# A change to a kernel

A Trainium2 kernel in raw Bass. Each change is traced through the code before it is run; then its result is given, and at the end why.

## The inputs

The reference program's inputs, by name, type and shape:

~~~text
x: float32 [4, 512, 128]
ctx_1024: float32 [4, 32, 128]
L0_xattn_Wq: float32 [128, 128]
L0_xattn_Wk: float32 [128, 128]
L0_xattn_Wv: float32 [128, 128]
L0_xattn_gru_wih: float32 [384, 128]
L0_xattn_gru_whh: float32 [384, 128]
L0_xattn_gru_bih: float32 [384]
L0_xattn_gru_bhh: float32 [384]
L0_xattn_slot_norm_w: float32 [128]
L0_xattn_input_norm_w: float32 [128]
L0_ffn_Wg: float32 [128, 8]
L0_ffn_W1: float32 [8, 128, 512]
L0_ffn_W2: float32 [8, 512, 128]
~~~

## The kernel

This version passes the check below. Parts that the changes do not touch are left out, as marked.

~~~python
import concourse.bass as bass
from concourse import mybir
from contextlib import ExitStack
def slot_attention_and_switch_ffn(
    nc: bass.Bass,
    x: bass.AP,
    ctx_in: bass.AP,
    Wq: bass.AP,
    Wk: bass.AP,
    Wv: bass.AP,
    wih: bass.AP,
    whh: bass.AP,
# ... lines 13 to 20 left out
):
# ... lines 22 to 26 left out
    AX = mybir.AxisListType.X
    P = 128
    B, N, D = x.shape
    M = ctx_in.shape[1]
    G3 = wih.shape[0]
    E = Wg.shape[1]
    H = W1.shape[2]
    CAP = N // E
    NG = 2
    BG = B // NG
    C = N // P
    CG = BG * C
    J = H // P
    NP = E // 2
    KG = BG * M
    NH = N // 2
    HS = [(hf, i) for hf in range(2) for i in range(BG)]
    SQ = 32
    NB = NH // SQ
    ITERS = 3
    HALVES = ITERS * NG
    EPS_RMS = 1e-6
# ... lines 49 to 55 stand in the diff
        def sb(name, shape, dt=f32):
            return ctx.enter_context(nc.sbuf_tensor(name, shape, dt))
        def sem(name):
            return ctx.enter_context(nc.semaphore(name))
        def sems(name, n):
            return [sem(f"{name}{i}") for i in range(n)]
        x_tok = sb("x_tok", [P, B * C, D])
        xn_tok = sb("xn_tok", [P, B * C, D])
        xT = sb("xT", [P, B, N])
        h = sb("h", [P, B, N])
        h2 = sb("h2", [P, B, N])
        Wq_t = sb("Wq_t", [P, D])
# ... lines 68 to 75 left out
        Wg_c = sb("Wg_c", [P, E])
# ... lines 77 to 82 left out
        VW = [sb(f"VW{b}", [P, G3]) for b in range(B)]
        W1_t = sb("W1_t", [P, E, H])
        W2_t = sb("W2_t", [P, E, J, D])
# ... lines 86 to 88 left out
        mean_w = sb("mean_w", [P, M])
        fold = sb("fold", [P, P])
        tri = sb("tri", [P, P], bf16)
# ... lines 92 to 98 stand in the diff
        rstd = sb("rstd", [P, B * C])
        gelu_one = sb("gelu_one", [P, 1])
        nmr = sb("nmr", [P, B * C])
        ssq = sb("ssq", [P, 1])
        rho_c = sb("rho_c", [P, 1])
        mse = [sb(f"mse{g}", [P, NB]) for g in range(NG)]
        rho = [sb(f"rho{g}", [P, NB]) for g in range(NG)]
        rhoT = [sb(f"rhoT{g}", [P, NH]) for g in range(NG)]
        sc = [sb(f"sc{g}", [P, NH]) for g in range(NG)]
        smax = [sb(f"smax{g}", [P, 1]) for g in range(NG)]
        nmax = [sb(f"nmax{g}", [P, 1]) for g in range(NG)]
# ... lines 110 to 127 left out
        lg = sb("lg", [P, B * C, E])
        lmax = sb("lmax", [P, B * C])
        lex = sb("lex", [P, B * C, E])
        lsum = sb("lsum", [P, B * C])
        gate = sb("gate", [P, B * C])
        first = sb("first", [P, B * C, E])
        fmax = sb("fmax", [P, B * C])
        mask = sb("mask", [P, B * C, E], bf16)
        mpos = sb("mpos", [P, B * C, E])
# ... lines 137 to 139 left out
        slot = sb("slot", [P, B * C])
        slot_r = sb("slot_r", [P, B * C], f32r)
        x_hi = sb("x_hi", [P, B * C, D], f32r)
        x_lo = sb("x_lo", [P, B * C, D], f32r)
        disp = sb("disp", [P, 2, C, N], f32r)
        comb = [sb(f"comb{k}", [P, B, N], f32r) for k in range(2)]
        y_hi = sb("y_hi", [P, 2, B, D], f32r)
        y_lo = sb("y_lo", [P, 2, B, D], f32r)
# ... lines 148 to 154 stand in the diff
        res = h
        ps = ctx.enter_context(nc.psum_tensor("ps", [P, 8, N], f32))
        bank = [ps[:, i, :] for i in range(8)]
        gate_bank = [ps[:, 2 * i:2 * i + 2, :] for i in range(BG)]
        RV = [a[:, :, 0:NH] for a in gate_bank]
        HV = [a[:, :, NH:N] for a in gate_bank]
# ... lines 161 to 169 stand in the diff
        vw_bank = [bank[1], bank[6], bank[5], bank[0]]
# ... lines 171 to 177 stand in the diff
        bn_set = sem("bn_set")
        w1_in, w2_in = sem("w1_ld"), sem("w2_ld")
        out_done = sem("out_done")
        pool_set, dve_set, fold_set = (sem(n) for n in ("pool_set", "dve_set", "fold_set"))
        xstat, xmv, xrstd, xnorm, xnT, hinit, xTp, xTc = (
            sem(n) for n in ("xstat", "xmv", "xrstd", "xnorm", "xnT", "hinit", "xTp", "xTc"))
        cssq, crho, cnorm, wtr, wtr_c, kv_p, kv_c, m_p, m_c, vw_p, vw_c, hb_set = (
            sem(n) for n in ("cssq", "crho", "cnorm", "wtr", "wtr_c", "kv_p", "kv_c", "m_p", "m_c", "vw_p", "vw_c", "hb_set"))
        names = ["h_ready", "sq", "ms", "msT", "mse", "rho", "rhoT", "smax", "nmax", "exp", "einv",
# ... lines 187 to 199 stand in the diff
        def halves(a):
            return a.rearrange("p (f n) -> p f n", f=2)
        @block.sync
        def _(sp):
            def load_x(b):
                sp.dma_start(x_tok[:, b * C:(b + 1) * C, :],
# ... lines 206 to 208 left out
            sp.dma_start(Wq_t[:, :], Wq).then_inc(wq_in, 16)
            sp.dma_start(whh_t[:, :, :], whh.rearrange("(a p) d -> p a d", p=P)).then_inc(whh_in, 16)
            sp.dma_start(bias_rows[0:3, :], bih.rearrange("(a d) -> a d", d=D)).then_inc(bias_in, 16)
            sp.dma_start(bias_rows[3:6, :], bhh.rearrange("(a d) -> a d", d=D)).then_inc(bias_in, 16)
            sp.dma_start(Wg_t[:, :], Wg).then_inc(wg_in, 16)
            sp.dma_start(wih_t[:, :, :], wih.rearrange("(a p) d -> p a d", p=P)).then_inc(wih_in, 16)
            load_x(2)
            load_x(3)
            sp.wait_ge(bn_set, 1)
            for k in range(2):
                sp.dma_start(bn_rows[k * M:k * M + 1, :],
                             bhh[2 * D:G3].rearrange("(a d) -> a d", d=D)).then_inc(bn_in, 16)
            sp.wait_ge(wih_in, 16)
# ... lines 222 to 228 stand in the diff
        @block.gpsimd
        def _(pool):
            nc.gpsimd.memset(ident[:, :], 0.0).then_inc(pool_set, 1)
            nc.gpsimd.memset(tri[:, :], 1.0).then_inc(pool_set, 1)
            pool.wait_ge(pool_set, 2)
            nc.gpsimd.affine_select(out=ident[:, :], in_=ident[:, :], compare_op=ALU.not_equal, fill=1.0,
                                    base=0, pattern=[[-1, P]], channel_multiplier=1).then_inc(pool_set, 1)
            nc.gpsimd.affine_select(out=tri[:, :], in_=tri[:, :], compare_op=ALU.is_gt, fill=0.0,
                                    base=0, pattern=[[1, P]], channel_multiplier=-1).then_inc(pool_set, 1)
            nc.gpsimd.iota(slot_iota[:, :], [[1, N]], base=0, channel_multiplier=0,
# ... lines 239 to 245 stand in the diff
            nc.gpsimd.tensor_scalar(rho_c[:, :], ssq[:, :], 1.0 / D, EPS_RMS, ALU.mult, ALU.add).then_inc(crho, 1)
            pool.wait_ge(crho, 1)
            nc.gpsimd.tensor_tensor(rho_c[:, :], rho_c[:, :], mhalf[:, 0:1], ALU.pow).then_inc(crho, 1)
            def x_rstd(b):
                cs = slice(b * C, (b + 1) * C)
                pool.wait_ge(xmv, (b + 1) * C)
                nc.gpsimd.tensor_scalar(rstd[:, cs], mv[:, cs, 1], 1.0, EPS_LN, ALU.mult, ALU.add).then_inc(xrstd, 1)
                pool.wait_ge(xrstd, 2 * b + 1)
                nc.gpsimd.tensor_tensor(rstd[:, cs], rstd[:, cs], mhalf[:, 0:C], ALU.pow).then_inc(xrstd, 1)
# ... lines 255 to 270 left out
            def z_scale(g, i, t):
                s, b, k = S[g], batch(g, i), BG * t + i + 1
                pool.wait_ge(s["tz"], k)
                nc.gpsimd.tensor_scalar(d_b[:, b, :], z_b[:, b, :], 0.5, 0.5, ALU.mult, ALU.add).then_inc(s["z"], 1)
            def z_times(g, i, t):
                s, b, k = S[g], batch(g, i), BG * t + i + 1
                pool.wait_ge(s["z"], k)
                nc.gpsimd.tensor_tensor(d_b[:, b, :], d_b[:, b, :], h[:, b, :], ALU.mult).then_inc(s["zh"], 1)
            def x2_rstd(b):
                cs = slice(b * C, (b + 1) * C)
                pool.wait_ge(x2mv, (b + 1) * C)
# ... lines 282 to 299 stand in the diff
            for half in range(HALVES - 1):
                t, g = divmod(half, NG)
                ot, og = divmod(half + 1, NG)
# ... lines 303 to 306 left out
                z_times(g, 1, t)
            t, g = ITERS - 1, NG - 1
            z_scale(g, 0, t)
# ... lines 310 to 323 stand in the diff
            act.dma_start(norm_rows[0:1, :], slot_w.rearrange("(a d) -> a d", d=D)).then_inc(norms_in, 16)
            act.dma_start(norm_rows[1:2, :], input_w.rearrange("(a d) -> a d", d=D)).then_inc(norms_in, 16)
            act.dma_start(Wk_t[:, :], Wk).then_inc(wkv_in, 16)
            act.dma_start(Wv_t[:, :], Wv).then_inc(wkv_in, 16)
            act.wait_ge(pool_set, 4)
            nc.scalar.activation(ident_r[:, :], ident[:, :], ACT.Copy)
            def x_out(b):
                act.wait_ge(xTp, b + 1)
                nc.scalar.activation(xT[:, b, :], (x_bank[b] if b < 2 else late_x_bank[b - 2])[:, :],
                                     ACT.Copy).then_inc(xTc, 1)
# ... lines 334 to 367 left out
            def reset(g, i, t):
                s, b, k = S[g], batch(g, i), BG * t + i + 1
                act.wait_ge(s["rh"], k)
                nc.scalar.activation(halves(r_b[:, b, :]), RV[i], ACT.Tanh, bias=half_b[:, 0:1],
                                     scale=0.5).then_inc(s["tr"], 1)
            def update(g, i, t):
                s, b, k = S[g], batch(g, i), BG * t + i + 1
                act.wait_ge(s["zp"], k)
                nc.scalar.activation(halves(z_b[:, b, :]), ZV[i], ACT.Tanh, bias=half_b[:, 1:2],
                                     scale=0.5).then_inc(s["tz"], 1)
            def candidate(g, i, t):
                s, b, k = S[g], batch(g, i), BG * t + i + 1
                act.wait_ge(s["xn"], k)
                nc.scalar.activation(halves(n_b[:, b, :]), HV[i], ACT.Tanh, bias=cols[:, 2:3]).then_inc(s["n"], 1)
            def x2_out(b):
                cs = slice(b * C, (b + 1) * C)
                act.wait_ge(x2P, b + 1)
                nc.scalar.activation(x2_tok[:, cs, :], back2_bank[b][:, :].rearrange("p (c d) -> p c d", d=D),
                                     ACT.Copy).then_inc(x2c, 1)
            def x2_norm(b):
                act.wait_ge(x2nm, b + 1)
                for c in range(b * C, (b + 1) * C):
                    nc.scalar.activation(xln[:, c, :], x2_tok[:, c, :], ACT.Identity, bias=nmr[:, c:c + 1],
# ... lines 391 to 404 stand in the diff
                                     ACT.Copy).then_inc(xeC, 1)
            def rows_out(b):
                act.wait_ge(srP, b + 1)
                nc.scalar.activation(srow[:, b, :], row_bank[b][:, :], ACT.Copy).then_inc(srC, 1)
            def gelu_table():
                act.wait_ge(dve_set, 3)
                nc.scalar.activation(gelu_one[:, :], mhalf[:, 0:1], ACT.Gelu_apprx_tanh)
# ... lines 412 to 424 left out
            for half in range(HALVES - 1):
# ... lines 426 to 431 left out
                candidate(g, 0, t)
                candidate(g, 1, t)
                exps(og, ot)
                if t + 1 < ITERS:
                    square(g, 0, t + 1)
                    square(g, 1, t + 1)
            t, g = ITERS - 1, NG - 1
            reset(g, 0, t)
            reset(g, 1, t)
# ... lines 441 to 498 stand in the diff
            v.memset(mean_w[:, :], 1.0 / D).then_inc(dve_set, 1)
            v.memset(ones_b[:, :], 1.0).then_inc(dve_set, 1)
            v.memset(mhalf[:, :], -0.5).then_inc(dve_set, 1)
# ... lines 502 to 504 left out
            v.tensor_scalar(center[:, :], ident[:, :], -1.0 / D, None, ALU.add).then_inc(dve_set, 1)
            dve.wait_ge(ctx_in_s, 16)
            v.tensor_tensor_reduce(out=ctx_sq[:, :], in0=ctx_t[:, :], in1=ctx_t[:, :], scale=1.0, scalar=0.0,
                                   op0=ALU.mult, op1=ALU.add, accum_out=ssq[:, 0:1]).then_inc(cssq, 1)
# ... lines 509 to 594 left out
            def weigh_n(g, i, t):
                s, b, k = S[g], batch(g, i), BG * t + i + 1
                dve.wait_ge(s["tz"], k)
                dve.wait_ge(s["n"], k)
                v.scalar_tensor_tensor(out=n_b[:, b, :], in0=z_b[:, b, :], scalar=-1.0, in1=n_b[:, b, :],
                                       op0=ALU.add, op1=ALU.mult).then_inc(s["c"], 1)
# ... lines 601 to 606 left out
            def final_x(b):
                g, i = b // BG, b % BG
                dve.wait_ge(xTc, b + 1)
                dve.wait_ge(S[g]["h_ready"], BG * ITERS + i + 1)
                v.tensor_tensor(xT[:, b, :], xT[:, b, :], h[:, b, :], ALU.add).then_inc(x2T, 1)
# ... lines 612 to 616 left out
            def half_bn():
# ... lines 618 to 620 left out
                v.scalar_tensor_tensor(out=bn_half[M:2 * M, :], in0=bn_rows[M:2 * M, :], scalar=0.5,
                                       in1=bn_half[M:2 * M, :].bitcast(f32), op0=ALU.mult,
                                       op1=ALU.subtract).then_inc(bn_set, 1)
            def x2_stats(b):
                dve.wait_ge(x2c, b + 1)
                for c in range(b * C, (b + 1) * C):
                    v.bn_stats(stats[:, c, :], x2_tok[:, c, :]).then_inc(x2st, 1)
                for c in range(b * C, (b + 1) * C):
                    dve.wait_ge(x2st, c + 1)
                    v.bn_aggr(mv[:, c, :], stats[:, c, :]).then_inc(x2mv, 1)
            def x2_shift(b):
                cs = slice(b * C, (b + 1) * C)
# ... lines 633 to 643 stand in the diff
                v.tensor_tensor(x_lo[:, cs, :], xln[:, cs, :], x_hi[:, cs, :].bitcast(f32),
# ... lines 645 to 694 stand in the diff
            x_stats(2)
            x_stats(3)
            spread_rho(0, 0)
# ... lines 698 to 706 left out
            for half in range(HALVES - 1):
# ... lines 708 to 714 left out
                weigh_n(g, 0, t)
                weigh_n(g, 1, t)
# ... lines 717 to 720 left out
                spread_inv(og, ot)
                attention(og, ot)
                if t + 1 < ITERS:
# ... lines 724 to 790 stand in the diff
            tr = nc.tensor.transpose
            pe.wait_ge(pool_set, 4)
            def x_T(b):
# ... lines 794 to 796 left out
                to = x_bank[b] if b < 2 else late_x_bank[b - 2]
                for c in range(C):
                    last = tr(to[:, c * P:(c + 1) * P], x_tok[:, b * C + c, :], ident[:, :])
                last.then_inc(xTp, 1)
            def norm_T(b):
# ... lines 802 to 808 left out
                for c in range(C):
                    last = tr(x_bank[b][:, c * P:(c + 1) * P], xn_tok[:, b * C + c, :], ident[:, :])
# ... lines 811 to 891 left out
            def slots_n(g, i, t):
                s, b = S[g], batch(g, i)
                for hf in range(2):
                    mm(HV[i][:, hf, :], bn_half[:, :], one_r[:, :].broadcast_to([P, NH]), start=False, stop=False,
                       skip_group_check=True)
                for hf in range(2):
                    last = mm(HV[i][:, hf, :], whhT[:, 2 * P:3 * P], h[:, b, hf * NH:(hf + 1) * NH], start=False,
                              stop=False, skip_group_check=True)
                last.then_inc(s["hn"], 1)
            def slots_z(g, i, t):
# ... lines 902 to 913 left out
                for hf in range(2):
                    mm(ZV[i][:, hf, :], whhT[:, P:2 * P], h[:, b, hf * NH:(hf + 1) * NH], start=True, stop=False,
                       skip_group_check=True)
            def attn_gate(g, i, gate, to):
                b = batch(g, i)
                for hf in range(2):
                    p = hf * KG + i * M
                    last = mm(to[:, hf, :], VW[b][p:p + M, gate * P:(gate + 1) * P], attn[g][p:p + M, :],
                              start=False, stop=True, skip_group_check=True)
                return last
            def attn_r(g, t):
                pe.wait_ge(S[g]["attn"], t + 1)
                for i in range(BG):
                    attn_gate(g, i, 0, RV[i]).then_inc(S[g]["rh"], 1)
            def attn_z(g, t):
                for i in range(BG):
                    attn_gate(g, i, 1, ZV[i]).then_inc(S[g]["zp"], 1)
            def attn_n(g, t):
                pe.wait_ge(S[g]["q"], BG * (t + 1))
# ... lines 933 to 985 stand in the diff
            pe.wait_ge(m_c, 3)
            pe.wait_ge(kv_c, 2)
            def wih_T():
                pe.wait_ge(wih_in, 16)
                for a in range(3):
                    last = tr(bank[2][:, a * P:(a + 1) * P], wih_t[:, a, :], ident[:, :])
                last.then_inc(wtr, 1)
# ... lines 993 to 1017 left out
            for half in range(HALVES - 1):
# ... lines 1019 to 1031 left out
                if t + 1 < ITERS:
                    scores(g, t + 1)
                    mean_squares(g, t + 1)
            t, g = ITERS - 1, NG - 1
            attn_r(g, t)
            slots_z(g, 0, t)
            attn_z(g, t)
            attn_n(g, t)
            x2_back(0)
# ... lines 1041 to 1119 stand in the diff
def kernel(**inputs):
    import numpy as _np
    import concourse.bacc as _bacc
# ... lines 1123 to 1135 left out
~~~

## The check

Each version is built for the chip and then run in the instruction-level simulator with its race detector on. The run must end, and the outputs must be finite and agree with the reference within bounds. A version can fail by a data race, a semaphore race, a deadlock, NaN or inf, wrong values, a read of memory that it has not written, or a refusal by the build. The simulator fills memory that was never written with NaN and refuses most reads of bytes that still belong to an earlier tile.

## Change 1, to the kernel above

~~~diff
--- before.py
+++ after.py
@@ -49,7 +49,7 @@
     EPS_ATT = 1e-6
     EPS_LN = 1e-5
     SCALE = float(D) ** -0.5
-    DVE_HOT = [4, 4, 3, 3]
+    STEPS = NG * NP
     DROPPED = 1024.0
     ctx = ExitStack()
     with ctx:
@@ -92,7 +92,7 @@
         ones_b = sb("ones_b", [P, P], bf16)
         slot_iota = sb("slot_iota", [P, N])
         pair_iota = sb("pair_iota", [P, NP])
-        rev = sb("rev", [P, C, E])
+        rev = sb("rev", [P, CG, E])
         mhalf = sb("mhalf", [P, B * C])
         stats = sb("stats", [P, B * C, 6])
         mv = sb("mv", [P, B * C, 2])
@@ -148,7 +148,7 @@
         x2_tok = xn_tok
         xln = x_tok
         srow = q_b
-        hid = [a[:, :, :].rearrange("p b n -> p (b n)").rearrange("p (e j s) -> p e j s", e=2, j=J)
+        hid = [a[:, 0:BG, :].rearrange("p b n -> p (b n)").rearrange("p (e j s) -> p e j s", e=2, j=J)
                for a in (r_b, z_b)]
         xe = h2[:, :, :].rearrange("p b n -> p (b n)").rearrange("p (e b c) -> p e b c", e=E, b=B)
         oT = d_b
@@ -161,9 +161,10 @@
         ZV = [ps[:, 2 * (BG + i):2 * (BG + i) + 2, 0:NH] for i in range(BG)]
         sc_ps, ms_ps = bank[4][:, NH:N], bank[5][:, NH:N]
         sum_ps, den_ps = bank[6][:, NH:NH + 1], bank[7][:, NH:N]
-        tok_bank = [bank[0], bank[1], bank[4], bank[5]]
-        back2_bank = [bank[4], bank[5], bank[6], bank[7]]
-        row_bank = [bank[0], bank[1], bank[4], bank[5]]
+        acc_bank = [bank[4], bank[5]]
+        back2_bank = [bank[4], bank[5], bank[0], bank[1]]
+        choice_bank = [bank[6], bank[0]]
+        row_bank = [bank[4], bank[5], bank[0], bank[1]]
         disp_bank = [bank[2], bank[3], bank[0], bank[1]]
         x_bank = [bank[6], bank[7], bank[2], bank[3]]
         late_x_bank = [bank[1], bank[0]]
@@ -171,7 +172,7 @@
         VW_ORDER = [0, 3, 1, 2]
         hid_bank = [bank[2], bank[3]]
         y_bank = [bank[6], bank[7]]
-        back_bank = [bank[2], bank[3], bank[6], bank[7]]
+        back_bank = [bank[0], bank[1], bank[2], bank[3]]
         x_in = sems("x_in", B)
         ctx_in_s, wkv_in, wq_in, wih_in, whh_in = (sem(n) for n in ("ctx_ld", "wkv_ld", "wq_ld", "wih_ld", "whh_ld"))
         norms_in, bias_in, bn_in, wg_in = sem("norms_ld"), sem("bias_ld"), sem("bn_ld"), sem("wg_ld")
@@ -187,13 +188,13 @@
                  "den", "denT", "denc", "deni", "rdT", "attn", "omax", "fmx", "fold",
                  "rh", "xn", "zp", "tr", "hn", "q", "tz", "z", "zh", "n", "c"]
         S = [{k: sem(f"{k}_{'AB'[g]}") for k in names} for g in range(NG)]
-        x2T, x2P, x2st, x2mv, x2rs, x2nm, x2ln, x2lv, x2c, xhi, xlo, xlv = (
-            sem(n) for n in ("x2T", "x2P", "x2st", "x2mv", "x2rs", "x2nm", "x2ln", "x2lv", "x2c", "xhi", "xlo", "xlv"))
-        lgP, lmx, dl, gl, lx, ls, gt, fi, fm, mk, posP, pl, dspP = (
-            sem(n) for n in ("lgP", "lmx", "dl", "gl", "lx", "ls", "gt", "fi", "fm", "mk", "posP", "pl", "dspP"))
-        dsp, xeP, xeC, srP, srC, cmb, hidP, hidC, yP, yh, yl, accP, oTs, backP, go, fin = (
+        x2T, x2P, x2st, x2mv, x2rs, x2nm, x2ln, x2c, xhi, xlv = (
+            sem(n) for n in ("x2T", "x2P", "x2st", "x2mv", "x2rs", "x2nm", "x2ln", "x2c", "xhi", "xlv"))
+        lgP, lmx, dl, gl, lx, ls, gt, fi, fm, mk, posP, pl = (
+            sem(n) for n in ("lgP", "lmx", "dl", "gl", "lx", "ls", "gt", "fi", "fm", "mk", "posP", "pl"))
+        dsp, xeP, xeC, srP, srC, cmb, hidP, hidC, yP, yh, yl, accP, accD, oTs, backP, go, fin = (
             sem(n) for n in ("dsp", "xeP", "xeC", "srP", "srC", "cmb", "hidP", "hidC", "yP", "yh", "yl",
-                             "accP", "oTs", "backP", "go", "fin"))
+                             "accP", "accD", "oTs", "backP", "go", "fin"))
         block = ctx.enter_context(nc.Block())
         def batch(g, i):
             return BG * g + i
@@ -222,7 +223,7 @@
             sp.dma_start(W1_t[:, :, :], W1.rearrange("e d h -> d e h")).then_inc(w1_in, 16)
             sp.dma_start(W2_t[:, :, :, :], W2.rearrange("e (j p) d -> p e j d", p=P)).then_inc(w2_in, 16)
             for b in range(B):
-                sp.wait_ge(fin, (C, 2 * C, 2 * C + 1, 2 * C + 2)[b])
+                sp.wait_ge(fin, (C, 2 * C, 3 * C, 3 * C + 1)[b])
                 sp.dma_start(out[b].rearrange("(c p) d -> p c d", p=P),
                              res[:, b, :].rearrange("p (c d) -> p c d", d=D)).then_inc(out_done, 16)
             sp.wait_ge(out_done, 16 * B)
@@ -239,7 +240,7 @@
                            allow_small_or_imprecise_dtypes=True).then_inc(pool_set, 1)
             nc.gpsimd.iota(pair_iota[:, :], [[P, NP]], base=0, channel_multiplier=1,
                            allow_small_or_imprecise_dtypes=True).then_inc(pool_set, 1)
-            nc.gpsimd.iota(rev[:, :, :], [[0, C], [-1, E]], base=E, channel_multiplier=0,
+            nc.gpsimd.iota(rev[:, :, :], [[0, CG], [-1, E]], base=E, channel_multiplier=0,
                            allow_small_or_imprecise_dtypes=True).then_inc(pool_set, 1)
             pool.wait_ge(dve_set, 3)
             pool.wait_ge(cssq, 1)
@@ -282,18 +283,6 @@
                 nc.gpsimd.tensor_scalar(rstd[:, cs], mv[:, cs, 1], 1.0, EPS_LN, ALU.mult, ALU.add).then_inc(x2rs, 1)
                 pool.wait_ge(x2rs, 2 * b + 1)
                 nc.gpsimd.tensor_tensor(rstd[:, cs], rstd[:, cs], mhalf[:, 0:C], ALU.pow).then_inc(x2rs, 1)
-            def dispatch_hot(b):
-                pool.wait_ge(pl, 6 * b + 5)
-                if b >= 2:
-                    pool.wait_ge(xeP, b - 1)
-                for c in range(DVE_HOT[b], C):
-                    nc.gpsimd.tensor_scalar(disp[:, b % 2, c, :], slot_iota[:, :], slot[:, b * C + c:b * C + c + 1],
-                                            None, ALU.is_equal).then_inc(dspP, 1)
-            def x_low(b):
-                cs = slice(b * C, (b + 1) * C)
-                pool.wait_ge(xhi, b + 1)
-                nc.gpsimd.tensor_tensor(x_lo[:, cs, :], xln[:, cs, :], x_hi[:, cs, :].bitcast(f32),
-                                        ALU.subtract).then_inc(xlo, 1)
             rho_step(0, 0)
             x_rstd(2)
             x_rstd(3)
@@ -310,14 +299,8 @@
             z_times(g, 0, t)
             z_scale(g, 1, t)
             z_times(g, 1, t)
-            x2_rstd(0)
-            x2_rstd(1)
-            x_low(0)
-            x_low(1)
-            x2_rstd(2)
-            x2_rstd(3)
-            dispatch_hot(2)
-            dispatch_hot(3)
+            for b in range(B):
+                x2_rstd(b)
         @block.scalar
         def _(act):
             act.dma_start(ctx_t[:, :], ctx_in.rearrange("b m d -> (b m) d")).then_inc(ctx_in_s, 16)
@@ -391,14 +374,12 @@
                                          scale=rstd[:, c:c + 1]).then_inc(x2ln, 1)
             def x_high(b):
                 cs = slice(b * C, (b + 1) * C)
-                if b < 2:
-                    act.wait_ge(x2ln, (b + 1) * C)
-                else:
-                    act.wait_ge(x2lv, (b - 1) * C)
+                act.wait_ge(x2ln, (b + 1) * C)
                 nc.scalar.activation(x_hi[:, cs, :], xln[:, cs, :], ACT.Copy).then_inc(xhi, 1)
-            def gate_exp():
-                act.wait_ge(gl, 1)
-                nc.scalar.activation(lex[:, :, :], lg[:, :, :], ACT.Exp).then_inc(lx, 1)
+            def gate_exp(g):
+                cs = slice(g * CG, (g + 1) * CG)
+                act.wait_ge(gl, g + 1)
+                nc.scalar.activation(lex[:, cs, :], lg[:, cs, :], ACT.Exp).then_inc(lx, 1)
             def dispatched_out(b):
                 act.wait_ge(xeP, b + 1)
                 nc.scalar.activation(xe[:, :, b, :], disp_bank[b][:, :].rearrange("p (e c) -> p e c", c=CAP),
@@ -441,58 +422,73 @@
             update(g, 0, t)
             update(g, 1, t)
             candidate(g, 0, t)
+            candidate(g, 1, t)
             x2_out(0)
-            candidate(g, 1, t)
             x2_out(1)
             x2_norm(0)
             x_high(0)
             x2_norm(1)
             x_high(1)
-            x2_out(2)
+            gate_exp(0)
+            gelu_table()
+            dispatched_out(0)
+            dispatched_out(1)
+            def gelu(s):
+                if s == 1:
+                    act.wait_ge(S[1]["zh"], BG * ITERS)
+                if s >= 2:
+                    act.wait_ge(yP, s - 1)
+                for e in range(2):
+                    act.wait_ge(hidP, 2 * s + e + 1)
+                    nc.scalar.activation(hid[s % 2][:, e, :, :],
+                                         hid_bank[e][:, :].rearrange("p (j s) -> p j s", j=J),
+                                         ACT.Gelu_apprx_tanh).then_inc(hidC, 1)
+            def y_high(s):
+                act.wait_ge(yP, s + 1)
+                if s >= 2:
+                    act.wait_ge(accP, s - 1)
+                nc.scalar.activation(y_hi[:, s % 2, 0:BG, :],
+                                     y_bank[s % 2][:, 0:BG * D].rearrange("p (b d) -> p b d", d=D),
+                                     ACT.Copy).then_inc(yh, 1)
+            def summed_out(b):
+                act.wait_ge(accD, b + 1)
+                nc.scalar.activation(oT[:, b, :], acc_bank[b % BG][:, :], ACT.Copy).then_inc(oTs, 1)
+            gelu(0)
             rows_out(0)
             rows_out(1)
+            x2_out(2)
             x2_out(3)
+            gelu(1)
+            y_high(0)
+            x2_norm(2)
+            gelu(2)
             x_high(2)
+            x2_norm(3)
             x_high(3)
-            dispatched_out(0)
-            dispatched_out(1)
+            y_high(1)
+            gelu(3)
+            dispatched_out(2)
+            y_high(2)
+            dispatched_out(3)
+            y_high(3)
             rows_out(2)
-            gate_exp()
-            dispatched_out(2)
-            gelu_table()
-            dispatched_out(3)
             rows_out(3)
-            def gelu(k):
-                for e in range(2):
-                    for half in range(2):
-                        n = (2 * k + e) * 2 + half
-                        act.wait_ge(hidP, n + 1)
-                        dst = hid[k % 2][:, e, 2 * half:2 * half + 2, :]
-                        if k >= 2:
-                            act.wait_ge(yP, k - 1)
-                        nc.scalar.activation(dst, hid_bank[half][:, :].rearrange("p (a s) -> p a s", s=B * CAP),
-                                             ACT.Gelu_apprx_tanh).then_inc(hidC, 1)
-            def y_high(k):
-                act.wait_ge(yP, k + 1)
-                if k >= 2:
-                    act.wait_ge(accP, k - 1)
-                nc.scalar.activation(y_hi[:, k % 2, :, :], y_bank[k % 2][:, :].rearrange("p (b d) -> p b d", d=D),
-                                     ACT.Copy).then_inc(yh, 1)
-            gelu(0)
-            for k in range(NP):
-                if k + 1 < NP:
-                    gelu(k + 1)
-                y_high(k)
-            for b in range(B):
-                act.wait_ge(accP, NP - 1 + b + 1)
-                nc.scalar.activation(oT[:, b, :], tok_bank[b][:, :], ACT.Copy).then_inc(oTs, 1)
-            act.wait_ge(gt, 1)
-            for b in range(2, B):
-                act.wait_ge(backP, b + 1)
-                for c in range(C):
-                    n = b * C + c
-                    nc.scalar.activation(oT[:, b, c * P:(c + 1) * P], back_bank[b][:, c * P:(c + 1) * P], ACT.Copy,
-                                         scale=gate[:, n:n + 1]).then_inc(go, 1)
+            gelu(4)
+            summed_out(0)
+            summed_out(1)
+            for s in range(NP, STEPS):
+                if s + 1 < STEPS:
+                    gelu(s + 1)
+                else:
+                    gate_exp(1)
+                y_high(s)
+            summed_out(2)
+            act.wait_ge(gt, 2)
+            act.wait_ge(backP, B)
+            for c in range(C):
+                n = (B - 1) * C + c
+                nc.scalar.activation(oT[:, B - 1, c * P:(c + 1) * P], back_bank[B - 1][:, c * P:(c + 1) * P],
+                                     ACT.Copy, scale=gate[:, n:n + 1]).then_inc(go, 1)
         @block.vector
         def _(dve):
             v = nc.vector
@@ -633,11 +629,6 @@
                 dve.wait_ge(x2rs, 2 * b + 2)
                 v.scalar_tensor_tensor(out=nmr[:, cs], in0=mv[:, cs, 0], scalar=-1.0, in1=rstd[:, cs],
                                        op0=ALU.mult, op1=ALU.mult).then_inc(x2nm, 1)
-            def x2_norm(b):
-                dve.wait_ge(x2rs, 2 * b + 2)
-                for c in range(b * C, (b + 1) * C):
-                    v.tensor_scalar(xln[:, c, :], x2_tok[:, c, :], mv[:, c, 0:1], rstd[:, c:c + 1],
-                                    ALU.subtract, ALU.mult).then_inc(x2lv, 1)
             def x_low(b):
                 cs = slice(b * C, (b + 1) * C)
                 dve.wait_ge(xhi, b + 1)
@@ -645,50 +636,52 @@
                                 ALU.subtract).then_inc(xlv, 1)
             def wide(a, cs):
                 return a[:, cs].unsqueeze(2).broadcast_to([P, cs.stop - cs.start, E])
-            def choose(b):
-                cs = slice(b * C, (b + 1) * C)
-                logits = back2_bank[b][:, 0:C * E].rearrange("p (c e) -> p c e", e=E)
-                dve.wait_ge(lgP, b + 1)
-                v.reduce_max(lmax[:, cs], logits, AX).then_inc(lmx, 1)
-                dve.wait_ge(lmx, b + 1)
-                v.tensor_tensor(lg[:, cs, :], logits, wide(lmax, cs), ALU.subtract).then_inc(dl, 1)
-                dve.wait_ge(dl, b + 1)
+            def choices(g):
+                return choice_bank[g][:, 0:CG * E].rearrange("p (c e) -> p c e", e=E)
+            def choose(g):
+                cs = slice(g * CG, (g + 1) * CG)
+                dve.wait_ge(lgP, BG * (g + 1))
+                v.reduce_max(lmax[:, cs], choices(g), AX).then_inc(lmx, 1)
+                dve.wait_ge(lmx, g + 1)
+                v.tensor_tensor(lg[:, cs, :], choices(g), wide(lmax, cs), ALU.subtract).then_inc(dl, 1)
+                dve.wait_ge(dl, g + 1)
                 v.scalar_tensor_tensor(out=first[:, cs, :], in0=lg[:, cs, :], scalar=0.0, in1=rev[:, :, :],
                                        op0=ALU.is_ge, op1=ALU.mult).then_inc(fi, 1)
-                dve.wait_ge(fi, b + 1)
+                dve.wait_ge(fi, g + 1)
                 v.reduce_max(fmax[:, cs], first[:, cs, :], AX).then_inc(fm, 1)
-                dve.wait_ge(fm, b + 1)
+                dve.wait_ge(fm, g + 1)
                 v.tensor_tensor(mask[:, cs, :], first[:, cs, :], wide(fmax, cs), ALU.is_equal).then_inc(mk, 1)
-            def place(b):
-                cs = slice(b * C, (b + 1) * C)
-                dve.wait_ge(posP, b + 1)
-                v.tensor_tensor(mpos[:, cs, :], back2_bank[b][:, 0:C * E].rearrange("p (c e) -> p c e", e=E),
-                                mask[:, cs, :], ALU.mult).then_inc(pl, 1)
-                dve.wait_ge(pl, 6 * b + 1)
+            def place(g):
+                cs = slice(g * CG, (g + 1) * CG)
+                dve.wait_ge(posP, g + 1)
+                v.tensor_tensor(mpos[:, cs, :], choices(g), mask[:, cs, :], ALU.mult).then_inc(pl, 1)
+                dve.wait_ge(pl, 6 * g + 1)
                 v.reduce_sum(posr[:, cs], mpos[:, cs, :], AX).then_inc(pl, 1)
-                dve.wait_ge(pl, 6 * b + 2)
+                dve.wait_ge(pl, 6 * g + 2)
                 v.tensor_scalar(over[:, cs], posr[:, cs], float(CAP), DROPPED, ALU.is_ge, ALU.mult).then_inc(pl, 1)
                 v.scalar_tensor_tensor(out=slot0[:, cs], in0=fmax[:, cs], scalar=-float(CAP), in1=posr[:, cs],
                                        op0=ALU.mult, op1=ALU.add).then_inc(pl, 1)
-                dve.wait_ge(pl, 6 * b + 4)
+                dve.wait_ge(pl, 6 * g + 4)
                 v.scalar_tensor_tensor(out=slot[:, cs], in0=slot0[:, cs], scalar=float(CAP * E), in1=over[:, cs],
                                        op0=ALU.add, op1=ALU.add).then_inc(pl, 1)
-                dve.wait_ge(pl, 6 * b + 5)
+                dve.wait_ge(pl, 6 * g + 5)
                 v.tensor_copy(slot_r[:, cs], slot[:, cs]).then_inc(pl, 1)
             def dispatch_hot(b):
                 if b >= 2:
                     dve.wait_ge(xeP, b - 1)
-                for c in range(DVE_HOT[b]):
+                for c in range(C):
                     v.tensor_scalar(disp[:, b % 2, c, :], slot_iota[:, :], slot[:, b * C + c:b * C + c + 1], None,
                                     ALU.is_equal).then_inc(dsp, 1)
-            def scale_logits():
-                dve.wait_ge(x2rs, 2 * B)
-                v.tensor_tensor(lg[:, :, :], lg[:, :, :], wide(rstd, slice(0, B * C)), ALU.mult).then_inc(gl, 1)
-            def gates():
-                dve.wait_ge(lx, 1)
-                v.reduce_sum(lsum[:, :], lex[:, :, :], AX).then_inc(ls, 1)
-                dve.wait_ge(ls, 1)
-                v.reciprocal(gate[:, :], lsum[:, :]).then_inc(gt, 1)
+            def scale_logits(g):
+                cs = slice(g * CG, (g + 1) * CG)
+                dve.wait_ge(x2rs, 2 * BG * (g + 1))
+                v.tensor_tensor(lg[:, cs, :], lg[:, cs, :], wide(rstd, cs), ALU.mult).then_inc(gl, 1)
+            def gates(g):
+                cs = slice(g * CG, (g + 1) * CG)
+                dve.wait_ge(lx, g + 1)
+                v.reduce_sum(lsum[:, cs], lex[:, cs, :], AX).then_inc(ls, 1)
+                dve.wait_ge(ls, g + 1)
+                v.reciprocal(gate[:, cs], lsum[:, cs]).then_inc(gt, 1)
             half_biases()
             half_bn()
             squares(0, 0)
@@ -724,67 +717,87 @@
                     squares(g, t + 1)
             t, g = ITERS - 1, NG - 1
             final_x(0)
+            final_x(1)
             reset_hn(g, 0, t)
             reset_hn(g, 1, t)
-            final_x(1)
+            weigh_n(g, 0, t)
             x2_stats(0)
-            weigh_n(g, 0, t)
+            x2_stats(1)
             choose(0)
+            x2_shift(0)
+            x2_shift(1)
+            weigh_n(g, 1, t)
+            place(0)
+            dispatch_hot(0)
+            x_low(0)
+            dispatch_hot(1)
+            scale_logits(0)
+            x_low(1)
             new_slots(g, 0, t)
             final_x(2)
-            weigh_n(g, 1, t)
-            x2_shift(0)
-            x2_stats(1)
             new_slots(g, 1, t)
-            choose(1)
             final_x(3)
-            place(0)
-            x2_shift(1)
-            place(1)
-            dispatch_hot(0)
-            x2_stats(2)
-            choose(2)
-            dispatch_hot(1)
-            x2_stats(3)
-            x2_norm(2)
-            place(2)
-            choose(3)
-            dispatch_hot(2)
-            x_low(2)
-            x2_norm(3)
-            scale_logits()
-            place(3)
-            dispatch_hot(3)
-            x_low(3)
-            gates()
-            def combine_hot(k):
-                if k >= 2:
-                    dve.wait_ge(accP, k - 1)
-                for b in range(B):
+            gates(0)
+            def combine_hot(s):
+                if s >= 2:
+                    dve.wait_ge(accP, s - 1)
+                g, k = divmod(s, NP)
+                for b in range(BG * g, BG * (g + 1)):
                     dve.wait_ge(srC, b + 1)
-                    v.tensor_scalar(comb[k % 2][:, b, :], srow[:, b, :], pair_iota[:, k:k + 1], None,
+                    v.tensor_scalar(comb[s % 2][:, b, :], srow[:, b, :], pair_iota[:, k:k + 1], None,
                                     ALU.is_equal).then_inc(cmb, 1)
-            def y_low(k):
-                dve.wait_ge(yh, k + 1)
-                if k >= 2:
-                    dve.wait_ge(accP, k - 1)
-                v.tensor_tensor(y_lo[:, k % 2, :, :], y_bank[k % 2][:, :].rearrange("p (b d) -> p b d", d=D),
-                                y_hi[:, k % 2, :, :].bitcast(f32), ALU.subtract).then_inc(yl, 1)
-            for k in range(NP):
-                combine_hot(k)
-                y_low(k)
-            dve.wait_ge(gt, 1)
-            for b in range(2):
+            def y_low(s):
+                dve.wait_ge(yh, s + 1)
+                if s >= 2:
+                    dve.wait_ge(accP, s - 1)
+                v.tensor_tensor(y_lo[:, s % 2, 0:BG, :],
+                                y_bank[s % 2][:, 0:BG * D].rearrange("p (b d) -> p b d", d=D),
+                                y_hi[:, s % 2, 0:BG, :].bitcast(f32), ALU.subtract).then_inc(yl, 1)
+            def gated_out(b):
                 dve.wait_ge(backP, b + 1)
                 for c in range(C):
                     n = b * C + c
                     v.scalar_tensor_tensor(out=res[:, b, c * D:(c + 1) * D], in0=back_bank[b][:, c * D:(c + 1) * D],
                                            scalar=gate[:, n:n + 1], in1=x2_tok[:, n, :],
                                            op0=ALU.mult, op1=ALU.add).then_inc(fin, 1)
-            for b in range(2, B):
-                dve.wait_ge(go, (b - 1) * C)
-                v.tensor_tensor(res[:, b, :], oT[:, b, :],
-                                x2_tok[:, b * C:(b + 1) * C, :].rearrange("p c d -> p (c d)"), ALU.add).then_inc(fin, 1)
+            combine_hot(0)
+            x2_stats(2)
+            x2_stats(3)
+            choose(1)
+            x2_shift(2)
+            x2_shift(3)
+            y_low(0)
+            combine_hot(1)
+            place(1)
+            dispatch_hot(2)
+            x_low(2)
+            y_low(1)
+            combine_hot(2)
+            dispatch_hot(3)
+            x_low(3)
+            scale_logits(1)
+            y_low(2)
+            combine_hot(3)
+            y_low(3)
+            combine_hot(4)
+            y_low(4)
+            combine_hot(5)
+            dve.wait_ge(gt, 1)
+            gated_out(0)
+            gated_out(1)
+            y_low(5)
+            combine_hot(6)
+            y_low(6)
+            combine_hot(7)
+            y_low(7)
+            gates(1)
+            dve.wait_ge(accD, B)
+            v.tensor_copy(oT[:, B - 1, :], acc_bank[BG - 1][:, :]).then_inc(oTs, 1)
+            dve.wait_ge(gt, 2)
+            gated_out(B - 2)
+            dve.wait_ge(go, C)
+            v.tensor_tensor(res[:, B - 1, :], oT[:, B - 1, :],
+                            x2_tok[:, (B - 1) * C:B * C, :].rearrange("p c d -> p (c d)"), ALU.add).then_inc(fin, 1)
         @block.tensor
         def _(pe):
             mm = nc.tensor.matmul
@@ -933,53 +946,52 @@
                 for i in range(BG):
                     attn_gate(g, i, 2, HV[i]).then_inc(S[g]["xn"], 1)
             def x2_back(b):
-                pe.wait_ge(S[1]["tz"], BG * (ITERS - 1) + (1 if b < 2 else 2))
+                if b < 2:
+                    pe.wait_ge(S[1]["tz"], BG * (ITERS - 1) + 1)
                 pe.wait_ge(x2T, b + 1)
                 for c in range(C):
                     last = tr(back2_bank[b][:, c * P:(c + 1) * P], xT[:, b, c * P:(c + 1) * P], ident[:, :])
                 last.then_inc(x2P, 1)
             def logits(b):
-                pe.wait_ge(x2c, b + 1)
+                g, i = divmod(b, BG)
+                if g == 0:
+                    pe.wait_ge(S[1]["tz"], BG * ITERS)
+                else:
+                    pe.wait_ge(x2c, BG + 1)
                 for c in range(C):
-                    last = mm(back2_bank[b][:, c * E:(c + 1) * E], xT[:, b, c * P:(c + 1) * P], Wg_c[:, :],
-                              start=True, stop=True)
+                    last = mm(choice_bank[g][:, (i * C + c) * E:(i * C + c + 1) * E], xT[:, b, c * P:(c + 1) * P],
+                              Wg_c[:, :], start=True, stop=True)
                 last.then_inc(lgP, 1)
-            def positions(b):
-                pe.wait_ge(mk, b + 1)
+            def positions(g):
+                pe.wait_ge(mk, g + 1)
+                to = choice_bank[g][:, 0:CG * E].rearrange("p (b c) -> p b c", b=BG)
+                of = mask[:, g * CG:(g + 1) * CG, :].rearrange("p (b c) e -> p b (c e)", b=BG)
                 for k in range(1, C):
-                    mm(back2_bank[b][:, k * E:C * E], ones_b[:, :],
-                       mask[:, b * C:(b + 1) * C - k, :].rearrange("p c e -> p (c e)"), start=(k == 1),
+                    mm(to[:, :, k * E:C * E], ones_b[:, :], of[:, :, 0:(C - k) * E], start=(k == 1),
                        stop=False, skip_group_check=True)
-                mm(back2_bank[b][:, 0:C * E], tri[:, :],
-                   mask[:, b * C:(b + 1) * C, :].rearrange("p c e -> p (c e)"),
-                   start=False, stop=True, skip_group_check=True).then_inc(posP, 1)
+                mm(to, tri[:, :], of, start=False, stop=True, skip_group_check=True).then_inc(posP, 1)
             def slot_rows(b):
-                pe.wait_ge(pl, 6 * b + 6)
-                if b < 2:
-                    pe.wait_ge(S[1]["n"], BG * (ITERS - 1) + 1)
+                g = b // BG
+                pe.wait_ge(pl, 6 * g + 6)
+                if g == 0:
+                    pe.wait_ge(x2c, BG)
+                else:
+                    pe.wait_ge(xeC, B)
                 for c in range(C):
                     last = mm(row_bank[b][:, c * P:(c + 1) * P],
                               slot_r[:, b * C + c:b * C + c + 1].broadcast_to([P, P]),
                               ident_r[:, :], start=True, stop=True)
                 last.then_inc(srP, 1)
             def dispatch(b):
-                if b < 2:
+                if b < BG:
                     pe.wait_ge(S[1]["n"], BG * ITERS)
                 else:
-                    pe.wait_ge(srC, b - 1)
+                    pe.wait_ge(x2c, B)
                 for part in (x_hi, x_lo):
-                    if part is x_hi:
-                        pe.wait_ge(xhi, b + 1)
-                    elif b < 2:
-                        pe.wait_ge(xlo, b + 1)
-                    else:
-                        pe.wait_ge(xlv, b - 1)
+                    pe.wait_ge(xhi if part is x_hi else xlv, b + 1)
                     for c in range(C):
                         if part is x_hi:
-                            if c < DVE_HOT[b]:
-                                pe.wait_ge(dsp, sum(DVE_HOT[:b]) + c + 1)
-                            else:
-                                pe.wait_ge(dspP, b * C - sum(DVE_HOT[:b]) + c - DVE_HOT[b] + 1)
+                            pe.wait_ge(dsp, b * C + c + 1)
                         last = mm(disp_bank[b][:, :], part[:, b * C + c, :], disp[:, b % 2, c, :],
                                   start=(c == 0 and part is x_hi), stop=(c == C - 1 and part is x_lo))
                 last.then_inc(xeP, 1)
@@ -1041,79 +1053,99 @@
             x2_back(1)
             logits(0)
             logits(1)
-            x2_back(2)
             positions(0)
-            positions(1)
-            x2_back(3)
             slot_rows(0)
             slot_rows(1)
-            logits(2)
             dispatch(0)
-            logits(3)
-            positions(2)
             dispatch(1)
-            positions(3)
-            slot_rows(2)
-            dispatch(2)
-            dispatch(3)
-            slot_rows(3)
-            def up(k):
+            def up(s):
+                g, k = divmod(s, NP)
                 for e in range(2):
                     ex_ = 2 * k + e
-                    rhs = xe[:, ex_, :, :].rearrange("p b c -> p (b c)")
-                    for half in range(2):
-                        n = 2 * ex_ + half
-                        if n >= 2:
-                            pe.wait_ge(hidC, n - 1)
-                        for a in range(2):
-                            j = 2 * half + a
-                            last = mm(hid_bank[half][:, a * B * CAP:(a + 1) * B * CAP],
-                                      W1_t[:, ex_, j * P:(j + 1) * P], rhs, start=True, stop=True)
-                        last.then_inc(hidP, 1)
-            def down(k):
-                if k == 0:
-                    pe.wait_ge(srC, B)
-                pe.wait_ge(hidC, 4 * (k + 1))
-                if k >= 2:
-                    pe.wait_ge(yl, k - 1)
-                for b in range(B):
+                    n = 2 * s + e
+                    if n >= 2:
+                        pe.wait_ge(hidC, n - 1)
+                    rhs = xe[:, ex_, BG * g:BG * (g + 1), :].rearrange("p b c -> p (b c)")
+                    for j in range(J):
+                        last = mm(hid_bank[e][:, j * BG * CAP:(j + 1) * BG * CAP],
+                                  W1_t[:, ex_, j * P:(j + 1) * P], rhs, start=True, stop=True)
+                    last.then_inc(hidP, 1)
+            def down(s):
+                k = s % NP
+                pe.wait_ge(hidC, 2 * (s + 1))
+                if s >= 2:
+                    pe.wait_ge(yl, s - 1)
+                for i in range(BG):
                     for j in range(J):
                         for e in range(2):
-                            last = mm(y_bank[k % 2][e * CAP:(e + 1) * CAP, b * D:(b + 1) * D],
-                                      hid[k % 2][:, e, j, b * CAP:(b + 1) * CAP], W2_t[:, 2 * k + e, j, :],
+                            last = mm(y_bank[s % 2][e * CAP:(e + 1) * CAP, i * D:(i + 1) * D],
+                                      hid[s % 2][:, e, j, i * CAP:(i + 1) * CAP], W2_t[:, 2 * k + e, j, :],
                                       start=(j == 0), stop=(j == J - 1))
                 last.then_inc(yP, 1)
-            def combine_batch(k, b):
-                pe.wait_ge(yl, k + 1)
-                pe.wait_ge(cmb, k * B + b + 1)
-                for part in (y_hi, y_lo):
-                    last = mm(tok_bank[b][:, :], part[:, k % 2, b, :], comb[k % 2][:, b, :],
-                              start=(k == 0 and part is y_hi), stop=(k == NP - 1 and part is y_lo))
-                if k == NP - 1 or b == B - 1:
-                    last.then_inc(accP, 1)
-            pe.wait_ge(w1_in, 16)
-            pe.wait_ge(w2_in, 16)
-            pe.wait_ge(xeC, B)
-            pe.wait_ge(srC, 2)
-            up(0)
-            for k in range(NP):
-                if k + 1 < NP:
-                    up(k + 1)
-                down(k)
-                if k > 0:
-                    for b in range(B):
-                        combine_batch(k - 1, b)
+            def combine(s):
+                g, k = divmod(s, NP)
+                pe.wait_ge(yl, s + 1)
+                if g > 0 and k == 0:
+                    pe.wait_ge(oTs, BG * g)
+                for i in range(BG):
+                    pe.wait_ge(cmb, BG * s + i + 1)
+                    for part in (y_hi, y_lo):
+                        last = mm(acc_bank[i][:, :], part[:, s % 2, i, :], comb[s % 2][:, BG * g + i, :],
+                                  start=(k == 0 and part is y_hi), stop=(k == NP - 1 and part is y_lo))
+                    if k == NP - 1:
+                        last.then_inc(accD, 1)
+                    elif i == BG - 1:
+                        last.then_inc(accP, 1)
+                if k == NP - 1:
+                    pe.wait_ge(accD, BG * (g + 1))
+                    pe.sem_inc(accP, 1)
             def back(b):
                 pe.wait_ge(oTs, b + 1)
+                if b < BG:
+                    pe.wait_ge(srC, B)
                 for c in range(C):
                     last = tr(back_bank[b][:, c * P:(c + 1) * P], oT[:, b, c * P:(c + 1) * P], ident[:, :])
                 last.then_inc(backP, 1)
-            combine_batch(NP - 1, 0)
-            combine_batch(NP - 1, 1)
-            for b in range(B):
-                if b + 2 < B:
-                    combine_batch(NP - 1, b + 2)
-                back(b)
+            pe.wait_ge(w1_in, 16)
+            pe.wait_ge(w2_in, 16)
+            pe.wait_ge(xeC, BG)
+            up(0)
+            x2_back(2)
+            x2_back(3)
+            up(1)
+            logits(2)
+            logits(3)
+            down(0)
+            up(2)
+            positions(1)
+            down(1)
+            combine(0)
+            up(3)
+            dispatch(2)
+            down(2)
+            combine(1)
+            dispatch(3)
+            down(3)
+            combine(2)
+            slot_rows(2)
+            slot_rows(3)
+            up(4)
+            combine(3)
+            up(5)
+            down(4)
+            back(0)
+            back(1)
+            up(6)
+            down(5)
+            combine(4)
+            up(7)
+            down(6)
+            combine(5)
+            down(7)
+            combine(6)
+            combine(7)
+            back(2)
+            back(3)
 _INS = ["x", "ctx_1024", "L0_xattn_Wq", "L0_xattn_Wk", "L0_xattn_Wv", "L0_xattn_gru_wih", "L0_xattn_gru_whh",
         "L0_xattn_gru_bih", "L0_xattn_gru_bhh", "L0_xattn_slot_norm_w", "L0_xattn_input_norm_w",
         "L0_ffn_Wg", "L0_ffn_W1", "L0_ffn_W2"]
~~~

### Trace

1. Hunks in diff order.
- `STEPS = NG * NP` replaces `DVE_HOT`.
- `rev` becomes [P, CG, E], with its iota.
- `hid` uses batches 0:BG of `r_b`, `z_b`.
- Bank maps: `acc_bank` 4,5; `back2_bank` 4,5,0,1; `choice_bank` 6,0; `row_bank` 4,5,0,1; `back_bank` 0,1,2,3.
- Semaphores: `x2lv`, `xlo`, `dspP` go, `accD` comes.
- Sync: `fin` thresholds.
- Pool: `dispatch_hot`, `x_low` removed.
- ACT: exp per group, gelu over 8 steps, `summed_out`, new order.
- DVE: `choose`/`place`/`gates` per group, `gated_out`, a last `tensor_copy` into `oT`.
- PE: logits, positions, dispatch, up, down, combine, back, new order.

2. Sizes. Banks are 2 KiB and `ps` is [P, 8, N] f32, so N=512, C=4, CG=8. The old hidden view needs J*CAP=256 and 2*B*CAP=512, so CAP=64, E=8, J=4, NP=4, STEPS=8. New `hid`: 2*4*128=1024=BG*N. One `hid_bank`: J*BG*CAP=512 columns, exactly a bank. `rev` grows by 128 bytes per partition.

3. Does `positions` accumulate correctly in one bank for two batches? `to` is [P,2,32]. k=1 starts, writing columns 8..31 of each batch and clearing the bank's bits; k=2,3 add to columns 16.., 24... The `tri` matmul with start=False adds on 8..31 and overwrites 0..7, whose bits are clear. That agrees with the Trainium skill's PSUM page. The slice `of[:, :, 0:(C-k)*E]` has matching widths 24, 16, 8.

4. Banks at the start of the tail. `x2_back(0/1)` writes 4,5 after `tz`>=5, when ZV[0] has been read. `logits(0)` writes bank 6 after `tz`>=6. `slot_rows(0/1)` reuses 4,5 after `x2c`>=2, the two `x2_out` reads. `dispatch(0)` writes bank 2 after `n`>=6. `up(0)` overwrites 2,3 after `xeC`>=2. `down(0)` writes bank 6: `place(0)` read it, and PE has passed `pl`>=6. Closed.

5. Bank 0 is reused most. `x2_back(2)` follows the `n`>=6 wait. `logits(2)` waits `x2c`>=3. `dispatch(2)` writes it after `dsp`>=9, which DVE issues after waiting `pl`>=11 in `place(1)`; its PSUM read had completed at `pl`>=7. Bank 1: `pe.wait_ge(x2c, B)` covers `x2_out(3)`. `slot_rows(2/3)` waits `xeC`>=4. `back(0)` waits `srC`>=4, so both row banks have been read.

6. Accumulators. `combine(0)` in bank 4 needs `cmb`>=1, which DVE gives after `srC`>=1, so `rows_out(0)` has read the bank; bank 5 likewise by `cmb`>=2. `combine(4)` restarts both banks after `oTs`>=2, the ACT copies `summed_out(0)` and `(1)`. At that point only ACT has incremented `oTs`, because DVE's copy needs `accD`>=4.

7. Counts of `accP`: combine 0,1,2 give 1,2,3. `combine(3)` gives `accD` 1,2, then waits `accD`>=2 and runs `pe.sem_inc(accP, 1)` to 4. A sequencer increment is no completion signal by itself according to the Trainium skill's PSUM page; here the wait on `accD` precedes it, so completion is established. Combine 4..6 give 5..7 and combine 7 gives 8. `combine_hot(5)` waits 4, `combine_hot(7)` and `y_low(7)` wait 6.

8. Deadlock, first trip. ACT `gelu(0)` needs `up(0)`, which needs `dispatched_out(0/1)`, earlier on ACT. `rows_out(0/1)` follow, then DVE `combine_hot(0)` proceeds. PE `up(1)` needs `hidC` 1,2, both from `gelu(0)`. `x2_stats(2)` needs `x2_out(2)`, which does not depend on it.

9. Middle trip. `dispatch(2)` needs `xhi`>=3, `dsp`>=9, `xlv`>=3. DVE reaches these after `y_low(0)` (`yh`>=1). ACT `y_high(0)` needs `down(0)`, earlier on PE. `dispatch(3)` needs `dispatch_hot(3)` after `combine_hot(2)`, whose `accP`>=1 comes from `combine(0)`. `y_high(3)` needs `down(3)` with `hidC`>=8, `yl`>=2. `slot_rows(2)` needs `dispatched_out(3)`, before `y_high(3)` on ACT. No cycle.

10. Last trip. `up(7)` needs `hidC` 13,14 from `gelu(6)`. `down(7)` needs `hidC`>=16, `yl`>=6. ACT runs `gate_exp(1)` (`gl`>=2), then `y_high(7)` (`yP`>=8). DVE `y_low(7)` gives `yl` 8, and `combine(7)` gives `accD` 3 then 4. `fin` totals 4, 8, 12, 13, agreeing with the four thresholds.

11. Who increments `oTs` after 2? ACT: `summed_out(2)` waits `accD`>=3, copies `acc_bank[0]` to `oT[:, 2, :]` and increments. DVE: `dve.wait_ge(accD, B)` then `v.tensor_copy(oT[:, B - 1, :], ...).then_inc(oTs, 1)`. PE: `back(2)` does `pe.wait_ge(oTs, b + 1)`, namely 3, and transposes `oT[:, 2, :]`.

12. Can DVE's increment come before ACT's? DVE's last tie to ACT is `gates(1)` waiting `lx`>=2, from `gate_exp(1)`; also `yh`>=8 from `y_high(7)`. Both precede `summed_out(2)` on ACT. Nothing on DVE waits for `summed_out(2)`. The two engines are unsynchronised, so after `accD`=4 either increment can be the third.

13. Does any other PE wait close it? Between `combine(7)` and `back(2)` there is only `oTs`>=3; `if b < BG` excludes the `srC` wait. If DVE's increment is first, `back(2)` can read batch 2 of `oT` while ACT writes it. The likely timing favours ACT, since `accD`=3 precedes 4, but nothing establishes that order. `back(3)` at `oTs`>=4 is sound: both increments are needed.

14. Hidden-buffer reuse: `gelu(s)` waits `yP`>=s-1 from s=2, so `down(s-2)` has read the buffer. `y_low` waits `accP`>=s-1. `gated_out(0)` writes `h` batch 0 only after `final_x(0)`. `new_slots` is not printed, so whether it touches `h2` during the earlier `xe` writes cannot be settled here.

15. Weighing: counts, banks and progress close in the printed code. The fault is `oTs`, incremented by two unordered engines while `back(2)` waits for 3. The wait can be met by different increments, so a semaphore race is forecast; the possible data race on `oT[:, 2, :]` follows from it and ranks behind. Values in the likely timing would be right.

Verdict before the run: it fails with a semaphore race (chance of passing: 8 in 100).

### Result

The version failed with a semaphore race.

~~~text
SemaphoreRace: PE (I-1922) waits for semaphore $237 oTs >= 3, which can be met by Activation (I-480) (incremented it to 3) and also by DVE (I-1071) (incremented it to 4): on hardware the wait may pass after either.
~~~

## Trying a fix

Steps 11 to 13 found this fault: `oTs` reaches 3 and 4 by ACT I-480 and DVE I-1071 in either order, while PE I-1922, `back(2)`, waits for 3. A separate semaphore for the DVE copy makes each count name its copy and keeps both copies concurrent.

~~~diff
--- before.py
+++ after.py
@@ -193,4 +193,5 @@
         lgP, lmx, dl, gl, lx, ls, gt, fi, fm, mk, posP, pl = (
             sem(n) for n in ("lgP", "lmx", "dl", "gl", "lx", "ls", "gt", "fi", "fm", "mk", "posP", "pl"))
+        oTv = sem("oTv")
         dsp, xeP, xeC, srP, srC, cmb, hidP, hidC, yP, yh, yl, accP, accD, oTs, backP, go, fin = (
             sem(n) for n in ("dsp", "xeP", "xeC", "srP", "srC", "cmb", "hidP", "hidC", "yP", "yh", "yl",
@@ -793,5 +794,5 @@
             gates(1)
             dve.wait_ge(accD, B)
-            v.tensor_copy(oT[:, B - 1, :], acc_bank[BG - 1][:, :]).then_inc(oTs, 1)
+            v.tensor_copy(oT[:, B - 1, :], acc_bank[BG - 1][:, :]).then_inc(oTv, 1)
             dve.wait_ge(gt, 2)
             gated_out(B - 2)
@@ -1101,5 +1102,8 @@
                     pe.sem_inc(accP, 1)
             def back(b):
-                pe.wait_ge(oTs, b + 1)
+                if b < B - 1:
+                    pe.wait_ge(oTs, b + 1)
+                else:
+                    pe.wait_ge(oTv, 1)
                 if b < BG:
                     pe.wait_ge(srC, B)
~~~

Only the three `summed_out` calls on ACT now raise `oTs`, so 3 means that batch 2 is copied. `oTv` has one producer, the DVE copy, and one wait, in `back(3)`; the copy depends only on `accD` reaching 4, so no cycle appears. One more semaphore is taken, with `oTs` at $237 of the 256 on the core, of which some are reserved. The rest of the tail, bank 3, `go` and `fin`, is ordered by printed waits. A fault hidden behind this one is the main risk. Chance of passing: 88 in 100.

The patched version passed the check.

The run confirms that the race on `oTs` is gone and that no later fault shows in the check; the patched version was not run on a chip. The patch cures the fault and leaves both copies unordered against each other, at the price of one semaphore. The forecast says "the copy depends only on `accD` reaching 4"; in DVE's program order it also follows `gates(1)`, which waits for `lx` at 2. No cycle follows from that.

## Why change 1 failed

With increments of 1, as here, a wait for at least a count is safe against an increment that it did not count only if that increment is ordered after the wait, or after the increments that it counted. DVE's was ordered after neither. That the engines are unsynchronised comes from the Trainium skill's overview.

Before the change, all four increments stood in one ACT loop over `b`, on one in-order queue.

A chip would be exposed too: if DVE finishes first, the transposes of `back(2)` can read `oT[:, 2, :]` while ACT is still writing it. That order was not run.

The trace in hindsight. Steps 11 to 13 decided it, and they hold: the message names the same wait and the same two incrementing engines, with ACT first as step 13 expected.

The possible data race on `oT[:, 2, :]` in step 13 follows from the same wait, and the patched version lacks it. Step 14 left the unprinted `new_slots` open. The failing result does not settle that doubt; the patch does not touch those lines, and the patched version passed the check.

To carry over. When several engines raise one counting semaphore, list every increment by engine. For each `wait_ge` where all increments are 1, check that every increment that it does not count is ordered after the wait, or after the increments that it counts. The counted increments themselves may come in any order.
